# A change to a kernel

A Trainium2 kernel in raw Bass. Each change is traced through the code before it is run; then its result is given, and at the end why.

## The inputs

From the reference program:

~~~python
kernel_name = 'mk_flamingo_gated_d2_seqx_r4_2f54d1'
~~~

The reference program's inputs, by name, type and shape:

~~~text
x: float32 [8, 256, 512]
ctx_2048: float32 [8, 256, 512]
mask_Bx1xSxS_fk0: float32 [8, 1, 256, 256]
g_xattn: float32 [2]
g_ffn: float32 [2]
L0_ffn_gate_w: float32 [64, 512]
L0_ffn_w_gate: float32 [64, 352, 512]
L0_ffn_w_up: float32 [64, 352, 512]
L0_ffn_w_down: float32 [64, 512, 352]
L0_ffn_sh_gate: float32 [704, 512]
L0_ffn_sh_up: float32 [704, 512]
L0_ffn_sh_down: float32 [512, 704]
L1_xattn_Wq: float32 [512, 512]
L1_xattn_Wk: float32 [512, 512]
L1_xattn_Wv: float32 [512, 512]
L1_xattn_Wo: float32 [512, 512]
L1_xattn_gate: float32 [1, 32, 1, 1]
L1_ffn_router_weight: float32 [8, 512]
L1_ffn_router_bias: float32 [8]
L1_ffn_gate_up_proj: float32 [8, 512, 1024]
L1_ffn_gate_up_proj_bias: float32 [8, 1024]
L1_ffn_down_proj: float32 [8, 512, 512]
L1_ffn_down_proj_bias: float32 [8, 512]
~~~

## The kernel

This version passes the check below. Parts that the changes do not touch are left out, as marked.

~~~python
import concourse.bass as bass
from concourse import mybir
from contextlib import ExitStack
F32 = mybir.dt.float32
U32 = mybir.dt.uint32
F32R = mybir.dt.float32r
ALU = mybir.AluOpType
ACT = mybir.ActivationFunctionType
AX = mybir.AxisListType
ds = bass.ds
P = 128
B, S, D = 8, 256, 512
T = B * S
TT = T // P
ST = S // P
# ... lines 16 to 19 left out
CT = CAP // P
# ... lines 21 to 27 left out
NTOK = 512
NH, HD = 32, 16
E1, I1, K1 = 8, 512, 2
JT = 3
JC = JT * P
# ... lines 33 to 38 left out
class Serial:
    def __init__(self, eng, sem, base, steps):
        self.eng, self.sem, self.base, self.steps, self.n = eng, sem, base, steps, 0
    def __call__(self, ins):
        self.n += 1
        ins.then_inc(self.sem, 1)
        self.eng.wait_ge(self.sem, self.base + self.n)
    def later(self, ins):
        self.n += 1
        ins.then_inc(self.sem, 1)
    def all(self):
        self.eng.wait_ge(self.sem, self.base + self.n)
    def close(self):
        assert self.n == self.steps, self.n
class Phase:
# ... lines 54 to 58 left out
    def ps(self, name, shape):
        return self.ctx.enter_context(self.nc.psum_tensor(self.prefix + name, shape, F32))
# ... lines 61 to 71 left out
def row(x, i):
    return x[:, ds(i, 1), :].rearrange("p o d -> p (o d)")
# ... lines 74 to 78 left out
ROW_STATS = 2 * TT
# ... lines 80 to 86 left out
        ph = Phase(nc, ctx, "i_")
# ... lines 88 to 108 left out
def layer0_attention(nc, t, d):
    scale = D ** -0.5
    with ExitStack() as ctx:
        ph = Phase(nc, ctx, "a_")
# ... lines 113 to 125 left out
        stats_ready, rstd_ready, q_ready, score_ready, bias_ready, prob_ready = ph.sems(
            "stats_ready rstd_ready q_ready score_ready bias_ready prob_ready")
        ctx_scaled, out_ready, x_added, batch_done, dve_step, pool_step, zero_ready = ph.sems(
# ... lines 129 to 146 left out
        def _(dve):
# ... lines 148 to 150 left out
            steps = 2 * DC
            with dve.Fori(0, B // 2) as j:
                for p in range(2):
# ... lines 154 to 168 left out
                    for s in range(ST):
                        dve.wait_ge(out_ready, ST * b + s + 1)
                        xs = row(t.x, ST * b + s)
# ... lines 172 to 190 left out
        def _(pe):
            pe.sem_inc(x_added, ST)
            with pe.Fori(0, B // 2) as j:
                for p in range(2):
# ... lines 195 to 197 left out
                    for e in range(DC):
                        for s in range(ST):
                            mm = pe.matmul(score[e][:, :], cn[p][:, s, e * P:(e + 1) * P], q[p][:, s, :], start=(s == 0), stop=(s == ST - 1))
                        mm.then_inc(score_ready, 1)
                    for s in range(ST):
                        pe.wait_ge(x_added, ST * b + s + 1)
                        for e in range(DC):
                            if s == 0:
                                pe.wait_ge(ctx_scaled, DC * b + e + 1)
                            mm = pe.matmul(out[s][:, :], cts[p][:, e, s * P:(s + 1) * P], prob[p][:, e, :], start=(e == 0), stop=(e == DC - 1))
                        mm.then_inc(out_ready, 1)
def transposed_tile(pe, psum, src, t):
    for c in range(DC):
        mm = pe.transpose(psum[:, c * P:(c + 1) * P], src[:, c * P:(c + 1) * P], t.ident[:, :])
# ... lines 212 to 230 left out
def route_and_share(nc, t, d):
    W = E0 + 2
    NF = len(FTS)
    NS = NTOK // P
    with ExitStack() as ctx:
        ph = Phase(nc, ctx, "r_")
# ... lines 237 to 269 left out
        exp_asked, exp_ready, chosen_ready, counted, placed, loads_ready, routed, dve_step, pool_step = ph.sems(
            "exp_asked exp_ready chosen_ready counted placed loads_ready routed dve_step pool_step")
        addr_ready, staged, tiles_staged, gate_done, up_done, silu_ready, h_ready, out_done, x_added = ph.sems(
# ... lines 273 to 311 left out
        def _(act):
            def copy_tile(i, p):
# ... lines 314 to 316 left out
                act.activation(xts[p][:, :], tp[p][:, :], ACT.Copy).then_inc(xts_ready, 1)
            def copy_logits(i, p):
                act.wait_ge(logit_ready, 2 + i + 1)
                act.activation(row(logit, i), lg[p][:, 0:E0], ACT.Copy).then_inc(logit_out, 1)
# ... lines 321 to 329 left out
            act.activation(logit[:, :, :], logit[:, :, :], ACT.Exp).then_inc(exp_ready, 1)
# ... lines 331 to 337 left out
        def _(dve):
            row_stats(dve, Serial(dve, dve_step, 0, ROW_STATS), t, stats6)
            dve.sem_inc(stats_ready, 1)
            dve.wait_ge(rstd_ready, 1)
            with dve.Fori(0, TT // 2) as j:
                for p in range(2):
# ... lines 344 to 346 left out
                    dve.tensor_scalar(xns[p][:, :], row(t.x, i), t.mv_at(i, 0), t.rstd_at(i), ALU.subtract, ALU.mult).then_inc(xn_ready, 1)
            dve.sem_inc(h_ready, 2)
            dve.sem_inc(x_added, 2)
            def hidden(n, k):
# ... lines 351 to 354 left out
                dve.tensor_tensor(h[0:m, k, :], sg[k % 2][0:m, :], pu[k % 2][0:m, :], ALU.mult).then_inc(h_ready, 1)
            def add(n, s):
                dve.wait_ge(out_done, n * NS + s + 1)
                xs = row(t.x, n * NS + s)
                dve.scalar_tensor_tensor(out=xs, in0=po[s % 2][:, :], scalar=t.gates[:, 1:2], in1=xs,
                                         op0=ALU.mult, op1=ALU.add).then_inc(x_added, 1)
# ... lines 361 to 366 left out
            dve.wait_ge(exp_ready, 1)
# ... lines 368 to 380 left out
            for i in range(1, TT + 1):
                ins = dve.tensor_tensor(chosen_before[:, i, :], chosen_before[:, i - 1, :], chosen[:, i - 1, :], ALU.add)
# ... lines 383 to 396 left out
            dve.sem_inc(placed, 1)
# ... lines 398 to 426 left out
        def _(pe):
            pe.sem_inc(tp_ready, 2)
            pe.sem_inc(logit_ready, 2)
# ... lines 430 to 434 left out
            def logits(i, p, first=False):
# ... lines 436 to 438 left out
                for c in range(DC):
                    mm = pe.matmul(lg[p][:, 0:E0], xts[p][:, c * P:(c + 1) * P], gate_wt[:, c, :], start=(c == 0), stop=(c == DC - 1))
                mm.then_inc(logit_ready, 1)
# ... lines 442 to 453 left out
            def up(n, k):
                f, m = FTS[k]
                pe.wait_ge(h_ready, n * NF + k + 1)
                for w, psum, done in ((wg, pg, gate_done), (wu, pu, up_done)):
                    for c in range(DC):
                        mm = pe.matmul(psum[k % 2][0:m, :], w[:, c, f:f + m], t.xt[:, c, ds(n * NTOK, NTOK)], start=(c == 0), stop=(c == DC - 1))
                    mm.then_inc(done, 1)
            def down(n):
                pe.wait_ge(h_ready, n * NF + NF + 2)
                for s in range(NS):
                    pe.wait_ge(x_added, n * NS + s + 1)
                    for k, (f, m) in enumerate(FTS):
                        mm = pe.matmul(po[s % 2][:, :], h[0:m, k, s * P:(s + 1) * P], wd[0:m, k, :], start=(k == 0), stop=(k == NF - 1))
                    mm.then_inc(out_done, 1)
# ... lines 468 to 473 left out
            for i in range(0, TT, TT // 2):
                pe.matmul(count[:, i:i + TT // 2, :], t.before[:, :], chosen[:, i:i + TT // 2, :], start=True, stop=False)
                mm = pe.matmul(count[:, i:i + TT // 2, :], t.ones[:, :], chosen_before[:, i:i + TT // 2, :], start=False, stop=True)
            mm.then_inc(counted, 1)
# ... lines 478 to 485 left out
def experts(nc, t, d):
    with ExitStack() as ctx:
        ph = Phase(nc, ctx, "e_")
        NF = len(FT0)
# ... lines 490 to 492 left out
        xs = [ph.sb(f"xs{p}", [P, CT, D]) for p in range(2)]
# ... lines 494 to 497 left out
        tp = [ph.ps(f"tp{p}", [P, D]) for p in range(2)]
        pg = [ph.ps(f"pg{p}", [P, D]) for p in range(2)]
        pu = [ph.ps(f"pu{p}", [P, D]) for p in range(2)]
        po = [ph.ps(f"po{p}", [P, D]) for p in range(2)]
# ... lines 502 to 516 left out
        def _(sp):
            with sp.Fori(0, E0 // 2) as j:
# ... lines 519 to 526 left out
        def _(pool):
            pool.sem_inc(tp_ready, 2 * CT)
            with pool.Fori(0, E0 // 2) as j:
                for p in range(2):
                    e = 2 * j + p
                    def body(n):
                        pool.wait_ge(tp_ready, CT * (e + 1))
                        pool.dma_start(xs[p][:, 0:n, :], d["slots"][ds(e * CAP, n * P), :].rearrange("(s p) d -> p s d", p=P)).then_inc(xs_in[p], 16)
                    by_load(pool, e, body)
        @block.scalar
        def _(act):
            def copy_rows(e, p):
                def body(n):
                    for s in range(n):
                        u = CT * e + s
                        act.wait_ge(tp_ready, 2 * CT + u + 1)
                        act.activation(xt[p][:, :, s * P:(s + 1) * P], tp[(CT * p + s) % 2][:, :].rearrange("p (c s) -> p c s", c=DC),
                                       ACT.Copy).then_inc(xt_ready, rest(n, s))
# ... lines 545 to 560 left out
            with act.Fori(0, E0 // 2 - 1) as j:
# ... lines 562 to 573 left out
        def _(dve):
            dve.sem_inc(h_ready, 2)
            dve.sem_inc(eo_ready, 2)
            def hidden_and_out(j, p, first=False):
                e = 2 * j + p
                def body(n):
                    for k, (f, m) in enumerate(FT0):
# ... lines 581 to 584 left out
                        dve.tensor_tensor(h[p][0:m, k, 0:n * P], sg[q][0:m, 0:n * P], pu[q][0:m, 0:n * P], ALU.mult).then_inc(h_ready, 1)
                    if not first:
# ... lines 587 to 591 left out
            for p in range(2):
                hidden_and_out(0, p, first=True)
            with dve.Fori(1, E0 // 2) as j:
# ... lines 595 to 597 left out
        def _(pe):
            pe.sem_inc(out_done, 2 * CT)
            pe.sem_inc(xt_ready, 2)
            def transposes(j, e, p):
                def body(n):
                    pe.wait_ge(xs_in[p], 16 * (j + 1))
                    for s in range(n):
                        pe.wait_ge(xt_ready, CT * e + s + 1)
                        transposed_tile(pe, tp[(CT * p + s) % 2], xs[p][:, s, :], t).then_inc(tp_ready, rest(n, s))
                by_load(pe, e, body)
            def up(j, e, p):
                def body(n):
                    pe.wait_ge(weights_in[p], 16 * (2 + NF) * (j + 1))
                    pe.wait_ge(xt_ready, 2 + CT * (e + 1))
                    for k, (f, m) in enumerate(FT0):
# ... lines 613 to 615 left out
                        for c in range(DC):
                            mm = pe.matmul(pg[q][0:m, 0:n * P], wg[p][:, c, f:f + m], xt[p][:, c, 0:n * P], start=(c == 0), stop=(c == DC - 1))
                        mm.then_inc(gate_done, 1)
                        for c in range(DC):
                            mm = pe.matmul(pu[q][0:m, 0:n * P], wu[p][:, c, f:f + m], xt[p][:, c, 0:n * P], start=(c == 0), stop=(c == DC - 1))
                        mm.then_inc(up_done, 1)
                by_load(pe, e, body)
            def down(e, p):
                def body(n):
                    pe.wait_ge(h_ready, 2 + NF * (e + 1))
                    for s in range(n):
                        pe.wait_ge(eo_ready, CT * e + s + 1)
                        for k, (f, m) in enumerate(FT0):
                            mm = pe.matmul(po[(CT * p + s) % 2][:, :], h[p][0:m, k, s * P:(s + 1) * P], wd[p][0:m, k, :], start=(k == 0), stop=(k == NF - 1))
                        mm.then_inc(out_done, rest(n, s))
                by_load(pe, e, body)
            transposes(0, 0, 0)
            with pe.Fori(0, E0 // 2 - 1) as j:
# ... lines 634 to 644 left out
def combine(nc, t, d, prefix, choices):
    with ExitStack() as ctx:
        ph = Phase(nc, ctx, prefix)
# ... lines 648 to 655 left out
        def _(pool):
            pool.tensor_scalar(low[:, :, :], t.addr[:, :, :], 1.0, None, ALU.max).then_inc(addr_ready, 1)
            pool.wait_ge(addr_ready, 1)
            pool.tensor_scalar(addr_f[:, :, :], low[:, :, :], -1.0, None, ALU.add).then_inc(addr_ready, 1)
            pool.wait_ge(addr_ready, 2)
            with pool.Fori(0, TT // 2) as j:
                for p in range(2):
                    i = 2 * j + p
                    pool.wait_ge(y_used, choices * (i + 1))
                    pool.tensor_copy(frm[p][:, :], row(addr_f, i)).then_inc(staged, 1)
                    pool.wait_ge(staged, i + 1)
                    pool.sem_inc(tiles_staged, 1)
# ... lines 668 to 672 left out
        def _(dve):
            dve.sem_inc(y_used, 2 * choices)
            with dve.Fori(0, TT // 2) as j:
                for p in range(2):
                    i = 2 * j + p
                    dve.wait_ge(gathered[p], 16 * choices * (j + 1))
                    for k in range(choices):
                        xs = row(t.x, i)
                        w = t.weight[:, ds(i, 1), k:k + 1].rearrange("p o k -> p (o k)")
                        dve.scalar_tensor_tensor(out=xs, in0=y[p][:, k, :], scalar=w, in1=xs, op0=ALU.mult, op1=ALU.add).then_inc(y_used, 1)
# ... lines 683 to 685 left out
        ph = Phase(nc, ctx, "m_")
# ... lines 687 to 693 left out
            layer0_attention(nc, t, d)
            route_and_share(nc, t, d)
        experts(nc, t, d)
        combine(nc, t, d, "c_", K0)
def layer1_attention(nc, t, d):
    NU = ST * NH // 2
    NM = NH // 8
# ... lines 701 to 706 stand in the diff
    with ExitStack() as ctx:
        ph = Phase(nc, ctx, "q_")
        stats6 = ph.sb("stats6", [P, TT, 6])
        wq = ph.sb("wq", [P, DC, D])
        wk = ph.sb("wk", [P, DC, D])
        wv = ph.sb("wv", [P, DC, D])
        wo = ph.sb("wo", [P, NG, D])
        rope = ph.sb("rope", [P, 2, S])
        rep = ph.sb("rep", [P, 2, 2, 4, P], F32R)
        head_gate = ph.sb("head_gate", [P, NH // 2, 4])
        mask = ph.sb("mask", [P, ST, S])
        cxt = ph.sb("cxt", [P, DC, S])
        qs = ph.sb("qs", [P, NH // 2, S], F32R)
        ks = ph.sb("ks", [P, NH // 2, 2 * S], F32R)
        vv = ph.sb("vv", [P, KT, NH, HD])
        masked = ph.sb("masked", [P, 2, 2, S])
# ... lines 723 to 725 left out
        total = [ph.sb(f"total{p}", [P, 4]) for p in range(2)]
        share = [ph.sb(f"share{p}", [P, 4]) for p in range(2)]
        norm = [ph.sb(f"norm{p}", [P, 4]) for p in range(2)]
        prob = [ph.sb(f"prob{p}", [P, 2, 2 * S]) for p in range(NP)]
        probt, probt_at = [], []
        for p in range(2):
            probt_at.append(nc.sbuf_base)
            probt.append(ph.sb(f"probt{p}", [P, 4, KT, S]))
        turned, straight = ([x[:, k, :, :] for x in probt] for k in range(2))
        part_bytes = NM * S * 4
        high, low = ([nc.alloc_sbuf_tensor_at(f"q_{name}{p}", [P, NM, S], F32R, offset=probt_at[p] + k * part_bytes) for p in range(2)]
                     for name, k in (("high", 2), ("low", 3)))
        ots = ph.sb("ots", [P, NG, S])
# ... lines 739 to 746 stand in the diff
            "q_done k_done ak_done v_done av_done q_turned k_turned q_split k_split ak_high ak_split v_ready")
        rep_in, rep_ready, stack_done, stacked_act, stacked_dve = ph.sems("rep_in rep_ready stack_done stacked_act stacked_dve")
        score_ready, mask_used, top_ready, exp_ready, norm_ready, prob_ready, tps_ready, probt0_ready, probt1_ready, value_done = ph.sems(
            "score_ready mask_used top_ready exp_ready norm_ready prob_ready tps_ready probt0_ready probt1_ready value_done")
        ot_copied, out_ready, x_added, dve_step, pool_step, norm_seen, dve_seen = ph.sems("ot_copied out_ready x_added dve_step pool_step norm_seen dve_seen")
        block = ctx.enter_context(nc.Block())
        def stack_tiles(c):
            kind, m, a = c // 8, c // 4 % 2 * 2, c % 4
            dst = (qs[:, :, :], ks[:, :, 0:S], ks[:, :, S:2 * S])[kind]
            return kind, m, a, dst[:, 4 * m + a:4 * m + a + 5:4, :]
        def unit(u):
            g, s, pr = u // 4, u // 2 % 2, u % 2
            return g, s, pr, 2 * g + pr
        def value_parts(i):
            v = i - LT - 4
            if v == NU - 4:
                return [(NG - 1, n) for n in range(KT)]
            return [(v // 4, v % 4)] if 0 <= v < NU - 4 else []
        @block.sync
        def _(sp):
            for w, n in ((wq, "wq"), (wk, "wk"), (wv, "wv")):
                sp.dma_start(w[:, :, :], d[n].rearrange("(c p) n -> p c n", p=P)).then_inc(weights_in, 16)
            sp.dma_start(wo[:, :, :], d["wo"]).then_inc(weights_in, 16)
            sp.dma_start(rope[:, :, :], d["rope"]).then_inc(weights_in, 16)
            sp.dma_start(probt[0][:, 0:2, :, :].rearrange("p a k s -> p (a k s)"), d["rep"]).then_inc(rep_in, 16)
            sp.dma_start(head_gate[:, :, :], d["head_gate"]).then_inc(weights_in, 16)
            def load(b):
                sp.dma_start(cxt[:, :, :], d["ctx_t"][ds(b, 1), :, :].rearrange("o (c p) s -> p (o c) s", p=P)).then_inc(ctx_in, 16)
# ... lines 775 to 778 left out
            with sp.Fori(1, B) as b:
# ... lines 780 to 784 left out
        def _(pool):
            pool.wait_ge(stats_ready, 1)
            row_rstd(pool, Serial(pool, pool_step, 0, 2), t)
            pool.sem_inc(rstd_ready, 1)
            with pool.Fori(0, B) as b:
                for u in range(NU):
                    pool.wait_ge(norm_ready, b * NU + u + 1)
                    pool.sem_inc(norm_seen, 1)
                    for k in range(4):
                        half = prob[u % NP][:, k % 2, (k // 2) * S:(k // 2 + 1) * S]
                        pool.tensor_scalar(half, half, norm[u % 2][:, k:k + 1], 1.0, ALU.mult, ALU.mult).then_inc(prob_ready, 1)
        @block.scalar
        def _(act):
            act.wait_ge(weights_in, 6 * 16)
            act.activation(head_gate[:, :, 2:4], head_gate[:, :, 2:4], ACT.Tanh).then_inc(gates_ready, 1)
            def prologue(b):
                for s in range(ST):
# ... lines 802 to 808 stand in the diff
                def values(k):
                    act.activation(vv[:, k, :, :], score[1 - k // ST][:, k % ST, :].rearrange("p (h d) -> p h d", d=HD), ACT.Copy).then_inc(v_ready, 1)
                for c in range(0, 8, 2):
                    stack(c)
                act.wait_ge(ak_done, b + 1)
                act.wait_ge(stack_done, NR * b + 8)
                act.activation(high[0][:, :, :], score[0][:, :, :].rearrange("p a (m s) -> p (a m) s", s=S), ACT.Copy).then_inc(ak_high, 1)
                act.wait_ge(v_done, b + 1)
                for k in range(ST):
                    values(k)
                for c in range(8, 16, 2):
                    stack(c)
                act.wait_ge(av_done, b + 1)
                for k in range(ST, KT):
                    values(k)
                for c in range(16, NR, 2):
                    stack(c)
                for i in range(NU + LT + 2):
                    if i == NU + LT - 1:
                        if not last:
                            prologue(b + 1)
                    v = i - LT
                    if 0 <= v < NU:
                        act.wait_ge(tps_ready, b * NU + v + 1)
                        g, s, pr, pair = unit(v)
                        if g >= 2 and v % 4 == 0:
                            act.wait_ge(value_done, b * NG + g - 1)
                        act.activation(probt[g % 2][:, 2 * pr + 1, :, s * P:(s + 1) * P], tps[:, 1, :].rearrange("p (n q) -> p n q", q=P), ACT.Copy).then_inc(probt1_ready, 1)
                    if i < NU:
                        act.wait_ge(top_ready, b * NU + i + 1)
                        if i >= NP:
                            act.wait_ge(tps_ready, b * NU + i - NP + 1)
                        for k in range(4):
                            src = masked[:, i % 2, k, :] if k < 2 else score[i % 2][:, k - 2, S:2 * S]
                            act.activation(prob[i % NP][:, k % 2, (k // 2) * S:(k // 2 + 1) * S], src, ACT.Exp,
                                           bias=ntop[i % 2][:, k:k + 1], accum_out=total[i % 2][:, k:k + 1]).then_inc(exp_ready, 1)
# ... lines 845 to 852 stand in the diff
        def _(dve):
            row_stats(dve, Serial(dve, dve_step, 0, ROW_STATS), t, stats6)
            dve.sem_inc(stats_ready, 1)
            dve.wait_ge(gates_ready, 1)
            step = Serial(dve, dve_step, ROW_STATS, 1)
            step(dve.memset(head_gate[:, :, 0:2], 1.0))
            dve.wait_ge(rep_in, 16)
            dve.tensor_copy(rep[:, :, :, :, :].rearrange("p a b c q -> p (a b c q)"), probt[0][:, 0:2, :, :].rearrange("p a k s -> p (a k s)")).then_inc(rep_ready, 1)
            dve.wait_ge(rep_ready, 1)
            dve.wait_ge(rstd_ready, 1)
            steps = 2 * 4 + 4 * NU
            def normalise(b):
                for s in range(ST):
                    dve.tensor_scalar(xns[:, s, :], row(t.x, ST * b + s), t.mv_at(ST * b + s, 0), t.rstd_at(ST * b + s),
                                      ALU.subtract, ALU.mult).then_inc(xn_ready, 1)
            def rotary(b, step):
                for n, done, raw_read, split in ((0, q_done, q_turned, q_split), (1, k_done, k_turned, k_split)):
                    dve.wait_ge(done, b + 1)
                    raw = score[n][:, :, :].rearrange("p a (m s) -> p (a m) s", s=S)
                    cos = rope[:, 0, :].unsqueeze(1).to_broadcast([P, NM, S])
                    sin = rope[:, 1, :].unsqueeze(1).to_broadcast([P, NM, S])
                    dve.sem_inc(dve_seen, 1)
                    step(dve.stream_shuffle(turned[n].rearrange("p m s -> p (m s)"), score[n][:, :, :].rearrange("p a f -> p (a f)"), SWAP))
                    dve.tensor_tensor(straight[n], raw, cos, ALU.mult).then_inc(raw_read, 1)
                    step(dve.tensor_tensor(turned[n], turned[n], sin, ALU.mult))
                    step(dve.tensor_tensor(straight[n], straight[n], turned[n], ALU.add))
                    step(dve.tensor_copy(high[n][:, :, :], straight[n]))
                    dve.tensor_tensor(low[n][:, :, :], straight[n], high[n][:, :, :].bitcast(F32), ALU.subtract).then_inc(split, 1)
            normalise(0)
# ... lines 882 to 889 stand in the diff
                for c in range(1, 8, 2):
                    stack(c)
                dve.wait_ge(ak_high, b + 1)
                dve.tensor_tensor(low[0][:, :, :], score[0][:, :, :].rearrange("p a (m s) -> p (a m) s", s=S), high[0][:, :, :].bitcast(F32), ALU.subtract).then_inc(ak_split, 1)
                for c in range(9, NR, 2):
                    stack(c)
                dve.wait_ge(mask_in, 16 * (b + 1))
                step(dve.tensor_scalar(mask[:, :, :], mask[:, :, :], FMIN, None, ALU.max))
                for i in range(NU + LT):
                    if i < NU:
                        g, s, pr, pair = unit(i)
# ... lines 901 to 906 stand in the diff
                                                           scalar=FMIN, op0=ALU.add, op1=ALU.max, accum_out=top[:, k:k + 1])
                            if i == NU - 1 and k == 1:
                                ins.then_inc(mask_used, 1)
# ... lines 910 to 928 stand in the diff
                    v = i - LT
                    if 0 <= v < NU:
                        dve.wait_ge(tps_ready, b * NU + v + 1)
                        g, s, pr, pair = unit(v)
# ... lines 933 to 950 stand in the diff
            def heads_by_position(psum, w, x):
                for m in range(NM):
                    for c in range(DC):
                        mm = pe.matmul(psum[:, m // 2, (m % 2) * S:(m % 2 + 1) * S], w[:, c, m * P:(m + 1) * P], x[:, c, :], start=(c == 0), stop=(c == DC - 1))
                return mm
            def positions_by_head(psum, w, x):
                for s in range(ST):
                    for c in range(DC):
                        mm = pe.matmul(psum[:, s, :], x[:, c, s * P:(s + 1) * P], w[:, c, :], start=(c == 0), stop=(c == DC - 1))
                return mm
            def turn(b):
                for s in range(ST):
                    pe.wait_ge(xn_ready, ST * b + s + 1)
                    transposed_tile(pe, score[1][:, s, :], xns[:, s, :], t).then_inc(xtp_ready, 1)
# ... lines 965 to 975 stand in the diff
                            pe.wait_ge((stacked_act, stacked_dve)[c % 2], NR // 2 * b + c // 2 - 1)
                        _, m, a, _ = stack_tiles(c)
                        n = kind % 2
                        pe.matmul(ring[c % 4], rep[:, min(kind, 1), 0, a, :], high[n][:, m:m + 2, :].rearrange("p m s -> p (m s)"), start=True, stop=False)
                        pe.matmul(ring[c % 4], rep[:, min(kind, 1), 1, a, :], low[n][:, m:m + 2, :].rearrange("p m s -> p (m s)"), start=False, stop=True).then_inc(stack_done, 1)
                pe.wait_ge(q_turned, b + 1)
# ... lines 982 to 988 stand in the diff
                pe.wait_ge(k_split, b + 1)
                stack(1)
                pe.wait_ge(ak_split, b + 1)
                positions_by_head(score[0], wv, cxt).then_inc(av_done, 1)
                stack(2)
                pe.wait_ge(stacked_act, NR // 2 * (b + 1))
                pe.wait_ge(stacked_dve, NR // 2 * (b + 1))
                pe.wait_ge(v_ready, KT * (b + 1))
                for i in range(NU + LT + 1):
                    if i < NU:
                        g, s, pr, pair = unit(i)
                        if i >= 2:
                            pe.wait_ge(exp_ready, 4 * (b * NU + i - 1))
                        for k in range(2):
                            mm = pe.matmul(score[i % 2][:, k, :], qs[64 * k:64 * k + 64, pair, s * P:(s + 1) * P], ks[64 * k:64 * k + 64, pair, :], start=True, stop=True)
                        mm.then_inc(score_ready, 1)
                    if i == NU + LT - 1 and not last:
                        turn(b + 1)
                    v = i - LT
                    if 0 <= v < NU:
                        pe.wait_ge(prob_ready, 4 * (b * NU + v + 1))
                        if v >= 1:
                            pe.wait_ge(probt0_ready, b * NU + v)
                            pe.wait_ge(probt1_ready, b * NU + v)
# ... lines 1013 to 1018 stand in the diff
                            pe.wait_ge(probt1_ready, b * NU + 4 * g + 4)
# ... lines 1020 to 1026 stand in the diff
                        q_product(b + 1)
# ... lines 1028 to 1040 stand in the diff
        t.addr = ph.sb("addr", [P, TT, 8])
        t.weight = ph.sb("weight", [P, TT, K1])
        t.mix = ph.sb("mix", [P, TT, E1])
        t.job_expert = ph.sb("job_expert", [P, NJ], U32)
        t.jobs = ph.sb("jobs", [P, 4], U32)
        with ExitStack() as inner:
            ph = Phase(nc, inner, "u_")
# ... lines 1048 to 1051 left out
def route1(nc, t, d):
    W = E1 + 8 - K1
    with ExitStack() as ctx:
        ph = Phase(nc, ctx, "w_")
# ... lines 1056 to 1070 left out
        total = ph.sb("total", [P, TT])
# ... lines 1072 to 1078 left out
        tp = [ph.ps(f"tp{p}", [P, D]) for p in range(2)]
        lg = [ph.ps(f"lg{p}", [P, D]) for p in range(2)]
        counts = ph.ps("counts", [P, D])
# ... lines 1082 to 1085 left out
        exp_asked, exp_ready, mix_ready, chosen_ready, counted, dve_step, pool_step = ph.sems(
            "exp_asked exp_ready mix_ready chosen_ready counted dve_step pool_step")
# ... lines 1088 to 1098 left out
        def _(pool):
            pool.sem_inc(xn_copied, 2)
            pool.wait_ge(stats_ready, 1)
            row_rstd(pool, Serial(pool, pool_step, 0, 2), t)
            pool.sem_inc(rstd_ready, 1)
            with pool.Fori(0, TT // 2) as j:
                for p in range(2):
                    i = 2 * j + p
                    pool.wait_ge(xn_ready, i + 1)
                    pool.tensor_copy(row(t.xn, i), xns[p][:, :]).then_inc(xn_copied, 1)
        @block.scalar
        def _(act):
            def copy_tile(i, p):
                act.wait_ge(tp_ready, 2 + i + 1)
                act.wait_ge(logit_ready, i + 1)
                act.activation(xts[p][:, :], tp[p][:, :], ACT.Copy).then_inc(xts_ready, 1)
            def copy_logits(i, p):
                act.wait_ge(logit_ready, 2 + i + 1)
                act.activation(logit[:, ds(i, 1), 0:E1].rearrange("p o e -> p (o e)"), lg[p][:, 0:E1], ACT.Copy).then_inc(logit_out, 1)
            copy_tile(0, 0)
            with act.Fori(0, TT // 2 - 1) as j:
# ... lines 1120 to 1126 left out
            act.activation(expd[:, :, :], expd[:, :, :], ACT.Exp).then_inc(exp_ready, 1)
        @block.vector
        def _(dve):
            row_stats(dve, Serial(dve, dve_step, 0, ROW_STATS), t, stats6)
            dve.sem_inc(stats_ready, 1)
            dve.wait_ge(rstd_ready, 1)
            with dve.Fori(0, TT // 2) as j:
                for p in range(2):
# ... lines 1135 to 1137 left out
                    dve.tensor_scalar(xns[p][:, :], row(t.x, i), t.mv_at(i, 0), t.rstd_at(i), ALU.subtract, ALU.mult).then_inc(xn_ready, 1)
            dve.wait_ge(logit_out, TT)
            dve.wait_ge(weights_in, 5 * 16)
            step = Serial(dve, dve_step, ROW_STATS, 4 + 2 * TT + TT + 3 + 16 + TT + 3 * K1)
            step(dve.tensor_tensor(logit[:, :, 0:E1], logit[:, :, 0:E1], router_b[:, :].unsqueeze(1).to_broadcast([P, TT, E1]), ALU.add))
# ... lines 1143 to 1151 left out
            for i in range(1, TT + 1):
                ins = dve.tensor_tensor(chosen_before[:, i, :], chosen_before[:, i - 1, :], chosen[:, i - 1, :], ALU.add)
# ... lines 1154 to 1157 left out
            dve.wait_ge(exp_ready, 1)
            step(dve.tensor_tensor(expd[:, :, :], expd[:, :, :], chosen[:, :, :], ALU.mult))
            step(dve.reduce_sum(total[:, :], expd[:, :, :], axis=AX.X))
            step(dve.reciprocal(total[:, :], total[:, :]))
            dve.tensor_tensor(t.mix[:, :, :], expd[:, :, :], over(total[:, :]), ALU.mult).then_inc(mix_ready, 1)
# ... lines 1163 to 1166 left out
            step(dve.tensor_tensor(jobs_up_to[:, :, :], jobs_of[:, :].unsqueeze(1).to_broadcast([P, E1, E1]), up_to[:, :, :], ALU.mult))
            step(dve.reduce_sum(job_end[:, :], jobs_up_to[:, :, :], axis=AX.X))
            step(dve.tensor_tensor(slot_base[:, :], job_end[:, :], jobs_of[:, :], ALU.subtract))
            step(dve.tensor_scalar(slot_base[:, :], slot_base[:, :], float(JC), 1.0, ALU.mult, ALU.add))
# ... lines 1171 to 1176 left out
            step(dve.reduce_sum(total[:, 0:2], job_counts[:, :].rearrange("p (j two) -> p two j", two=2), axis=AX.X))
            step(dve.tensor_copy(t.jobs[:, 1:3], total[:, 0:2]))
            step(dve.tensor_tensor(place[:, :, :], count, slot_base[:, :].unsqueeze(1).to_broadcast([P, TT, E1]), ALU.add))
            step(dve.tensor_tensor(place[:, :, :], place[:, :, :], chosen[:, :, :], ALU.mult))
# ... lines 1181 to 1183 left out
            dve.tensor_scalar(expd[:, :, :], t.mix[:, :, :], t.gates[:, 3:4], None, ALU.mult).then_inc(mix_ready, 1)
            dve.wait_ge(mix_ready, 2)
            for k in range(K1):
                slot = over(t.addr[:, :, k])
                step(dve.tensor_tensor(taken[:, :, 0:E1], place[:, :, :], slot, ALU.is_equal))
                step(dve.tensor_tensor(taken[:, :, 0:E1], taken[:, :, 0:E1], expd[:, :, :], ALU.mult))
# ... lines 1190 to 1192 left out
        def _(pe):
            pe.sem_inc(tp_ready, 2)
            pe.sem_inc(logit_ready, 2)
            def turn(i, p, first=False):
                pe.wait_ge(xn_ready, i + 1)
                if not first:
                    pe.wait_ge(xts_ready, i - 1)
                transposed_tile(pe, tp[p], xns[p], t).then_inc(tp_ready, 1)
            def logits(i, p, first=False):
                pe.wait_ge(xts_ready, i + 1)
                if not first:
                    pe.wait_ge(logit_out, i - 1)
                for c in range(DC):
                    mm = pe.matmul(lg[p][:, 0:E1], xts[p][:, c * P:(c + 1) * P], router_t[:, c, :], start=(c == 0), stop=(c == DC - 1))
                mm.then_inc(logit_ready, 1)
            pe.wait_ge(weights_in, 5 * 16)
            turn(0, 0, first=True)
            for i in range(2):
                turn(i + 1, 1 - i, first=(i == 0))
                logits(i, i, first=True)
            with pe.Fori(1, TT // 2 - 1) as j:
# ... lines 1214 to 1223 left out
def experts1(nc, t, d):
    NF = I1 // P
    with ExitStack() as ctx:
        ph = Phase(nc, ctx, "x_")
# ... lines 1228 to 1234 left out
        xs = [ph.sb(f"xs{p}", [P, JT, D]) for p in range(2)]
# ... lines 1236 to 1242 left out
        tp = [ph.ps(f"tp{p}", [P, D]) for p in range(2)]
# ... lines 1244 to 1250 left out
        addr_ready, scattered, down_b_in, mt_ready, mixt_ready, bias_ready, x_added, all_stored, bias_in, tp_ready, xt_ready, gate_done, up_done = ph.sems(
# ... lines 1252 to 1262 left out
        def _(sp):
# ... lines 1264 to 1271 left out
            for p in range(2):
                sp.dma_start(xs[p][:, :, :], slots_of(p)).then_inc(xs_in[p], 16)
            n = job_count(sp)
            with sp.Fori(1, NJ // 2) as j:
                for p in range(2):
                    job = 2 * j + p
                    with sp.If(n > job):
                        e = expert_of(sp, job)
                        sp.wait_ge(tp_ready, JT * (job - 1))
                        sp.dma_start(xs[p][:, :, :], slots_of(job)).then_inc(xs_in[p], 16)
# ... lines 1282 to 1284 left out
        def _(pool):
            pool.tensor_scalar(addr_f[:, :, :], t.addr[:, :, :], -1.0, None, ALU.add).then_inc(addr_ready, 1)
# ... lines 1287 to 1289 left out
            pool.sem_inc(addr_ready, 1)
# ... lines 1291 to 1295 left out
        def _(act):
            n = job_count(act)
            for k in range(DC):
                act.wait_ge(mt_ready, k + 1)
                act.activation(mixt[:, k * D:(k + 1) * D], mt[k][0:E1, :], ACT.Copy).then_inc(mixt_ready, 1)
            def copy_rows(job, p):
                for s in range(JT):
                    act.wait_ge(tp_ready, JT * job + s + 1)
                    act.activation(xt[p][:, :, s * P:(s + 1) * P], tp[(JT * p + s) % 2][:, :].rearrange("p (c s) -> p c s", c=DC),
                                   ACT.Copy).then_inc(xt_ready, 1)
            act.sem_inc(glu_ready, 2)
# ... lines 1307 to 1322 left out
            for p in range(2):
                act.wait_ge(stored[p], 16 * mine[p])
                act.sem_inc(all_stored, 1)
        @block.vector
        def _(dve):
            dve.sem_inc(eo_ready, 2)
            dve.sem_inc(up0_ready, 2)
            n = job_count(dve)
            with dve.Fori(0, TT // 2) as j:
                for p in range(2):
                    i = 2 * j + p
                    dve.wait_ge(bias_ready, i + 1)
                    dve.scalar_tensor_tensor(out=row(t.x, i), in0=po[p][:, :], scalar=t.gates[:, 3:4], in1=row(t.x, i),
                                             op0=ALU.mult, op1=ALU.add).then_inc(x_added, 1)
            dve.wait_ge(bias_in, 16)
            def one_job(job, j, p):
                e = expert_of(dve, job)
                def clamp_gate(k):
                    dve.wait_ge(gate_done, NF * job + k + 1)
                    dve.tensor_scalar(gate[k % 2][:, :], pg[k % 2][:, 0:JC], bgu[:, ds(e, 1), k:k + 1].rearrange("p o k -> p (o k)"),
                                      LIMIT, ALU.add, ALU.min).then_inc(gate_ready, 1)
                def clamp_up(k):
                    u = NF * job + k
                    dve.wait_ge(up_done, u + 1)
                    dve.tensor_scalar(up0[k % 2][:, :], pu[k % 2][:, 0:JC], bgu[:, ds(e, 1), NF + k:NF + k + 1].rearrange("p o k -> p (o k)"),
                                      LIMIT, ALU.add, ALU.min).then_inc(up0_ready, 1)
                    dve.wait_ge(up0_ready, 2 + u + 1)
                    dve.tensor_scalar(up1[k % 2][:, :], up0[k % 2][:, :], -LIMIT, 1.0, ALU.max, ALU.add).then_inc(up1_ready, 1)
                def glu(k):
                    u = NF * job + k
                    dve.wait_ge(sig_ready, u + 1)
                    dve.tensor_tensor(gate[k % 2][:, :], gate[k % 2][:, :], sig[k % 2][:, :], ALU.mult).then_inc(glu_ready, 1)
                    dve.wait_ge(glu_ready, 2 + u + 1)
                    dve.wait_ge(up1_ready, u + 1)
                    dve.tensor_tensor(h[p][:, k, :], gate[k % 2][:, :], up1[k % 2][:, :], ALU.mult).then_inc(h_ready, 1)
# ... lines 1358 to 1376 left out
        def _(pe):
            pe.sem_inc(xt_ready, 2)
            n = job_count(pe)
            def transposes(j, job, p):
                pe.wait_ge(xs_in[p], 16 * (j + 1))
                for s in range(JT):
                    pe.wait_ge(xt_ready, JT * job + s + 1)
                    transposed_tile(pe, tp[(JT * p + s) % 2], xs[p][:, s, :], t).then_inc(tp_ready, 1)
            def up(j, job, p):
                pe.wait_ge(weights_in[p], 32 * (j + 1))
                pe.wait_ge(xt_ready, 2 + JT * (job + 1))
                for k in range(NF):
                    pe.wait_ge(up0_ready, NF * job + k + 1)
                    for half, psum, done in ((0, pg, gate_done), (1, pu, up_done)):
                        for c in range(DC):
                            mm = pe.matmul(psum[k % 2][:, 0:JC], wgu[p][:, c, half, k * P:(k + 1) * P], xt[p][:, c, :], start=(c == 0), stop=(c == DC - 1))
                        mm.then_inc(done, 1)
            def down(job, p):
                pe.wait_ge(h_ready, NF * (job + 1))
                for s in range(JT):
                    pe.wait_ge(eo_ready, JT * job + s + 1)
                    for k in range(NF):
                        mm = pe.matmul(po[(JT * p + s) % 2][:, :], h[p][:, k, s * P:(s + 1) * P], wd[p][:, k, :], start=(k == 0), stop=(k == NF - 1))
                    mm.then_inc(out_done, 1)
            for k in range(DC):
                for i in range(DC * k, DC * (k + 1)):
                    mm = pe.transpose(mt[k][0:E1, (i % DC) * P:(i % DC + 1) * P], t.mix[:, i, :], t.ident[:, :])
                mm.then_inc(mt_ready, 1)
            pe.wait_ge(down_b_in, 16)
            for i in range(TT):
                if i % DC == 0:
                    pe.wait_ge(mixt_ready, i // DC + 1)
                if i >= 2:
                    pe.wait_ge(x_added, i - 1)
                pe.matmul(po[i % 2][:, :], mixt[:, i * P:(i + 1) * P], down_b[:, :], start=True, stop=True).then_inc(bias_ready, 1)
            pe.wait_ge(x_added, TT)
# ... lines 1413 to 1422 left out
def combine_and_store(nc, t, d):
    with ExitStack() as ctx:
        ph = Phase(nc, ctx, "y_")
# ... lines 1426 to 1444 left out
        def _(dve):
            for i in range(TT):
                dve.wait_ge(gathered[i], 16 * K1)
                for k in range(K1):
                    if k:
                        dve.wait_ge(y_added, (K1 - 1) * i + k)
                    ins = dve.scalar_tensor_tensor(out=t.x[:, i, :], in0=y[:, i, k, :], scalar=t.weight[:, i, k:k + 1], in1=t.x[:, i, :],
# ... lines 1452 to 1463 left out
        ph = Phase(nc, ctx, "g_")
# ... lines 1465 to 1470 left out
        t.gates = ph.sb("gates", [P, 4])
        t.ident = ph.sb("ident", [P, P])
        t.before = ph.sb("before", [P, P])
# ... lines 1474 to 1480 left out
def kernel(**inputs):
# ... lines 1482 to 1488 left out
    wo = np.zeros((128, NH // 4, D), np.float32)
# ... lines 1490 to 1504 left out
    head_gate = np.zeros((128, NH // 2, 4), np.float32)
# ... lines 1506 to 1540 left out
~~~

## The check

Each version is built for the chip and then run in the instruction-level simulator with its race detector on. The run must end, and the outputs must be finite and agree with the reference within bounds. A version can fail by a data race, a semaphore race, a deadlock, NaN or inf, wrong values, a read of memory that it has not written, or a refusal by the build. The simulator fills memory that was never written with NaN and refuses most reads of bytes that still belong to an earlier tile.

## Change 1, to the kernel above

~~~diff
--- before.py
+++ after.py
@@ -701,6 +701,7 @@
     NG = NH // 4
     NP = 4
     LT = 3
+    OS = NG // 2
     NR = 3 * NM * 4 // 2
     KT = 2 * ST
     SWAP = [i ^ (HD // 2) for i in range(32)]
@@ -739,8 +740,9 @@
         xt = prob[0][:, :, :].rearrange("p a (c s) -> p (a c) s", s=S)
         score = [ph.ps(f"score{p}", [P, 2, D]) for p in range(2)]
         tps = ph.ps("tps", [P, 2, D])
-        ot = [ph.ps(f"ot{p}", [P, D]) for p in range(2)]
-        ring = [tps[:, 0, :], tps[:, 1, :], ot[0][:, :], ot[1][:, :]]
+        ot = ph.ps("ot", [P, 2, S])
+        out = ph.ps("out", [P, D])
+        ring = [tps[:, 0, :], tps[:, 1, :], ot[:, :, :].rearrange("p a s -> p (a s)"), out[:, :]]
         weights_in, ctx_in, mask_in, gates_ready, stats_ready, rstd_ready, xn_ready, xtp_ready, xt_ready = ph.sems(
             "weights_in ctx_in mask_in gates_ready stats_ready rstd_ready xn_ready xtp_ready xt_ready")
         q_done, k_done, ak_done, v_done, av_done, q_turned, k_turned, q_split, k_split, ak_high, ak_split, v_ready = ph.sems(
@@ -802,7 +804,7 @@
                     act.wait_ge(xtp_ready, ST * b + s + 1)
                     act.activation(xt[:, :, s * P:(s + 1) * P], score[1][:, s, :].rearrange("p (c s) -> p c s", c=DC), ACT.Copy).then_inc(xt_ready, 1)
             prologue(0)
-            def batch(b, last=False):
+            def batch(b, first=False, last=False):
                 def stack(c):
                     act.wait_ge(stack_done, NR * b + c + 1)
                     act.activation(stack_tiles(c)[3], ring[c % 4].rearrange("p (t s) -> p t s", s=S), ACT.Copy).then_inc(stacked_act, 1)
@@ -845,8 +847,9 @@
                     for g, n in value_parts(i - 1):
                         if n == KT - 1:
                             act.wait_ge(value_done, b * NG + g + 1)
-                            act.activation(ots[:, g, :], ot[g % 2][:, 0:S], ACT.Copy).then_inc(ot_copied, 1)
-            with act.Fori(0, B - 1) as b:
+                            act.activation(ots[:, g, :], ot[:, g % 2, :], ACT.Copy).then_inc(ot_copied, 1)
+            batch(0, first=True)
+            with act.Fori(1, B - 1) as b:
                 batch(b)
             batch(B - 1, last=True)
         @block.vector
@@ -882,8 +885,12 @@
             step = Serial(dve, dve_step, ROW_STATS + 1, 8)
             rotary(0, step)
             step.close()
-            def batch(b, last=False):
-                step = Serial(dve, dve_step, ROW_STATS + 1 + 8 + b * steps, steps)
+            def add_output(b, s):
+                dve.wait_ge(out_ready, ST * b + s + 1)
+                xs = row(t.x, ST * b + s)
+                dve.scalar_tensor_tensor(out=xs, in0=out[:, :], scalar=t.gates[:, 2:3], in1=xs, op0=ALU.mult, op1=ALU.add).then_inc(x_added, 1)
+            def batch(b, first=False, last=False):
+                step = Serial(dve, dve_step, ROW_STATS + 1 + 8 + b * steps, steps - 8 if last else steps)
                 def stack(c):
                     dve.wait_ge(stack_done, NR * b + c + 1)
                     dve.tensor_copy(stack_tiles(c)[3], ring[c % 4].rearrange("p (t s) -> p t s", s=S)).then_inc(stacked_dve, 1)
@@ -901,6 +908,8 @@
                         dve.wait_ge(score_ready, b * NU + i + 1)
                         if i >= 2:
                             dve.wait_ge(exp_ready, 4 * (b * NU + i - 1))
+                        if i:
+                            dve.wait_ge(top_ready, b * NU + i)
                         dve.sem_inc(dve_seen, 1)
                         for k in range(2):
                             ins = dve.tensor_tensor_reduce(out=masked[:, i % 2, k, :], in0=score[i % 2][:, k, 0:S], in1=mask[:, s, :], scale=1.0,
@@ -910,19 +919,21 @@
                             else:
                                 step.later(ins)
                         step.later(dve.reduce_max(top[:, 2:4], score[i % 2][:, :, S:2 * S], axis=AX.X))
-                        step.all()
+                    v = i - 1
+                    if 0 <= v < NU:
+                        if v >= 2:
+                            dve.wait_ge(prob_ready, 4 * (b * NU + v - 1))
+                        dve.wait_ge(exp_ready, 4 * (b * NU + v + 1))
+                        step.later(dve.reciprocal(share[v % 2][:, :], total[v % 2][:, :]))
+                    step.all()
+                    if i < NU:
                         if i == NU - 1:
                             dve.wait_ge(mask_used, b + 1)
                         dve.tensor_scalar(ntop[i % 2][:, :], top[:, :], -1.0, None, ALU.mult).then_inc(top_ready, 1)
-                        dve.wait_ge(top_ready, b * NU + i + 1)
-                    v = i - 1
                     if 0 <= v < NU:
-                        g, s, pr, pair = unit(v)
-                        if v >= 2:
-                            dve.wait_ge(prob_ready, 4 * (b * NU + v - 1))
-                        dve.wait_ge(exp_ready, 4 * (b * NU + v + 1))
-                        step(dve.reciprocal(share[v % 2][:, :], total[v % 2][:, :]))
-                        dve.tensor_tensor(norm[v % 2][:, :], share[v % 2][:, :], head_gate[:, pair, :], ALU.mult).then_inc(norm_ready, 1)
+                        dve.tensor_tensor(norm[v % 2][:, :], share[v % 2][:, :], head_gate[:, unit(v)[3], :], ALU.mult).then_inc(norm_ready, 1)
+                    if i == NU - 1:
+                        dve.wait_ge(top_ready, (b + 1) * NU)
                     if v == NU - 1:
                         if not last:
                             normalise(b + 1)
@@ -933,18 +944,17 @@
                         if g >= 2 and v % 4 == 0:
                             dve.wait_ge(value_done, b * NG + g - 1)
                         dve.tensor_copy(probt[g % 2][:, 2 * pr, :, s * P:(s + 1) * P], tps[:, 0, :].rearrange("p (n q) -> p n q", q=P)).then_inc(probt0_ready, 1)
+                    if i in (OS, 2 * OS) and not first:
+                        add_output(b - 1, i // OS - 1)
                 if not last:
                     rotary(b + 1, step)
-                for s in range(ST):
-                    dve.wait_ge(out_ready, ST * b + s + 1)
-                    xs = row(t.x, ST * b + s)
-                    dve.scalar_tensor_tensor(out=xs, in0=tps[:, s, :], scalar=t.gates[:, 2:3], in1=xs, op0=ALU.mult, op1=ALU.add).then_inc(x_added, 1)
-                if last:
-                    step.steps = 4 * NU
                 step.close()
-            with dve.Fori(0, B - 1) as b:
+            batch(0, first=True)
+            with dve.Fori(1, B - 1) as b:
                 batch(b)
             batch(B - 1, last=True)
+            for s in range(ST):
+                add_output(B - 1, s)
         @block.tensor
         def _(pe):
             pe.wait_ge(weights_in, 6 * 16)
@@ -965,11 +975,18 @@
             def q_product(b):
                 pe.wait_ge(xt_ready, ST * b + ST)
                 heads_by_position(score[0], wq, xt).then_inc(q_done, 1)
-            pe.sem_inc(x_added, ST)
             turn(0)
             q_product(0)
             heads_by_position(score[1], wk, xt).then_inc(k_done, 1)
-            def batch(b, last=False):
+            def output_part(b, n):
+                s, g0 = n // OS, 2 * (n % OS)
+                if n == OS:
+                    pe.wait_ge(x_added, ST * b + 1)
+                for g in (g0, g0 + 1):
+                    mm = pe.matmul(out[:, :], ots[:, g, s * P:(s + 1) * P], wo[:, g, :], start=(g == 0), stop=(g == NG - 1))
+                if g == NG - 1:
+                    mm.then_inc(out_ready, 1)
+            def batch(b, first=False, last=False):
                 def stack(kind):
                     for c in range(8 * kind, 8 * kind + 8):
                         if c >= 4:
@@ -982,7 +999,6 @@
                 pe.wait_ge(ctx_in, 16 * (b + 1))
                 heads_by_position(score[0], wk, cxt).then_inc(ak_done, 1)
                 pe.wait_ge(q_split, b + 1)
-                pe.wait_ge(x_added, ST * (b + 1))
                 stack(0)
                 pe.wait_ge(k_turned, b + 1)
                 positions_by_head(score[1], wv, xt).then_inc(v_done, 1)
@@ -1013,6 +1029,10 @@
                         for k in range(2):
                             mm = transposed_tile(pe, tps[:, k, :], prob[v % NP][:, k, :], t)
                         mm.then_inc(tps_ready, 1)
+                    if i < 2 * OS and not first:
+                        output_part(b - 1, i)
+                    if i == 2 * OS + 1 and not first:
+                        pe.wait_ge(x_added, ST * b)
                     for g, n in value_parts(i):
                         if n == 0:
                             pe.wait_ge(probt0_ready, b * NU + 4 * g + 4)
@@ -1020,7 +1040,7 @@
                             if g >= 2:
                                 pe.wait_ge(ot_copied, b * NG + g - 1)
                         for c in range(4):
-                            mm = pe.matmul(ot[g % 2][32 * c:32 * c + HD, 0:S], vv[:, n, 4 * g + c, :], probt[g % 2][:, c, n, :], start=(n == 0), stop=(n == KT - 1))
+                            mm = pe.matmul(ot[32 * c:32 * c + HD, g % 2, :], vv[:, n, 4 * g + c, :], probt[g % 2][:, c, n, :], start=(n == 0), stop=(n == KT - 1))
                         if n == KT - 1:
                             mm.then_inc(value_done, 1)
                     if i == NU + LT - 1 and not last:
@@ -1028,13 +1048,12 @@
                 if not last:
                     heads_by_position(score[1], wk, xt).then_inc(k_done, 1)
                 pe.wait_ge(ot_copied, NG * (b + 1))
-                for s in range(ST):
-                    for g in range(NG):
-                        mm = pe.matmul(tps[:, s, :], ots[:, g, s * P:(s + 1) * P], wo[:, g, :], start=(g == 0), stop=(g == NG - 1))
-                    mm.then_inc(out_ready, 1)
-            with pe.Fori(0, B - 1) as b:
+            batch(0, first=True)
+            with pe.Fori(1, B - 1) as b:
                 batch(b)
             batch(B - 1, last=True)
+            for n in range(2 * OS):
+                output_part(B - 1, n)
 def moe1(nc, t, d):
     with ExitStack() as ctx:
         ph = Phase(nc, ctx, "v_")
~~~

### Trace

1. The diff, hunk by hunk.
 - `OS = NG // 2`: NG=8, so OS=4. Other constants: NU=32, LT=3, KT=4, NP=4, NR=24, NG=8.
 - PSUM: `ot` goes from two [P,512] tiles to one [P,2,256] tile. A new `out` [P,512] is added, and `ring[2]`, `ring[3]` become `ot`, `out`.
 - ACT: batch 0 is peeled. The copy reads `ot[:, g % 2, :]`.
 - DVE: `add_output`, step count `steps - 8` when last, a later `top_ready` wait, and the reciprocal folded in before a shared `step.all()`. Adds fall at i=4 and i=8, one batch late.
 - PE: `pe.sem_inc(x_added, ST)` and the wait before `stack(0)` are removed. `output_part` runs at i=0..7 of the next batch, with `x_added` waits at i=4 and i=9. Value matmuls write `ot[32c:32c+HD, g % 2, :]`.

2. PSUM space. Before: score 4 banks, tps 2, ot 2. Now: score 4, tps 2, ot 2·256·4 = 2048 bytes = 1, out 1. The total is 8 of 8, so it fits. A value matmul output is 256 fp32, inside one bank, at partition 0/32/64/96: legal.

3. Step counts on DVE. Each unit has two masked reductions, one reduce_max and one reciprocal: 4·32=128. Unit 31 with k=1 signals `mask_used` instead (-1), and the mask clamp adds one: 128. Rotary adds 8, giving 136 = `steps`; the last batch has 128 = `steps - 8`. `close()` holds.

4. Is `top` overwritten while its negation still reads it? At i≥1 `dve.wait_ge(top_ready, b * NU + i)` stands before the reductions. After i=31 the wait for `(b + 1) * NU` covers i=0 of the next batch. Closed.

5. Share, total, norm and ntop. Reciprocal v overwrites `share[v % 2]` after `prob_ready` 4(v-1), which follows norm v-2. ACT overwrites `total[v % 2]` at unit v+2 only after `top_ready` v+3, which follows `step.all()` of DVE trip v+1. `norm[v % 2]` is protected by the same `prob_ready`, and `ntop[i % 2]` by `exp_ready` 4(i-1). The norm multiply reads `share` after `step.all()`, the completion wait that the Trainium skill's VectorE page asks for on a same-engine read after write.

6. Does DVE trip i, now waiting for exp of unit i-1 before publishing top i, form a cycle? ACT's exp of i-1 needs `top_ready` i from the previous DVE trip, and `tps_ready` for unit i-4, which PE issues at its trip i-1. That transpose needs norm i-4, from DVE trip i-3. No cycle.

7. `x_added` without its initial 2. Batch b=1: PE at i=0..3 writes `out` with g=0..7, and `out_ready` reaches 1. DVE at i=4 adds, so `x_added` is 1. PE at i=4 waits for `ST * 0 + 1` = 1. DVE i=4 needs score 4, exp of unit 3 and tps unit 1, and what these need of PE is all issued before that wait. PE i=4..7 fills s=1, `out_ready` is 2; DVE i=8 adds, `x_added` is 2. PE i=9 waits for 2·1=2; DVE i=8 needs only PE up to i=8. Batch 7: the values are 13 and 14. The tail: `output_part(7, 4)` waits for 15, produced by the first tail `add_output`; the second gives 16. No deadlock.

8. `out` against `ring[3]`. Stack tiles c=3,7,…,23 are read by DVE. PE waits for `stacked_dve` 12(b+1) before the unit loop, so `output_part` starts after those reads. The next batch's `stack(0)` writes `out` after the i=9 wait, which covers both adds. Closed.

9. The removed `x_added` wait before `stack(0)`. `ring[0]`, `ring[1]` are tps: last read by probt copies of unit 31, and PE waits for `probt0_ready` and `probt1_ready` 32 before group 7. `ring[2]` is ot: PE ends the batch with `ot_copied` 8(b+1). Closed.

10. `ots` reuse. Batch b's ACT copy of group 0 follows `value_done`, from PE trip i=10. The deferred reads are at i≤7, and the i=9 wait follows them. The first deferred read follows `ot_copied` 8b. Closed.

11. Unwritten rows of `ot`. ACT reads all 128 partitions while the matmuls write 16 of each 32. `ring[2]` is the whole bank over both halves, so stack tiles have filled it first. `wo` starts from `np.zeros`; the lines filling it are left out, but the row use is as before.

12. Written bits. `start=(n == 0)` for group g+1 clears bits over the bank, including group g's half. Group g's n=3 has been issued before, since groups run in sequence on PE; group 6 ends at i=34 and group 7 runs at i=35. Clearing bits leaves data. No sum is lost.

13. Who touches the merged `ot` bank at one time? Group 0: parts n=0..3 at PE i=7..10, and `value_done` at i=10. ACT reads `ot[:, 0, :]` in its trip i=11, after the probt1 copy of unit 8 and four exps of unit 11. PE at i=11 starts group 1, n=0, writing `ot[..., 1, :]`. Its waits are `probt0_ready`/`probt1_ready` ≥ 8, met by units 0..7, and `if g >= 2: pe.wait_ge(ot_copied, b * NG + g - 1)`, which does not apply at g=1. Is PE held by ACT otherwise? Score 11 needs exp of unit 9, score 12 exp of unit 10. Transposes at i=11 need prob of unit 8. None of these follows ACT's group 0 copy.

14. For a middle group, g=4: PE i=23 waits for `ot_copied` ≥ 3, the copy of group 2. Group 3's copy, the fourth, is ACT trip 23 and reads half 1, while PE writes half 0. Again nothing orders the pair. Group 7 at i=35 waits for `ot_copied` ≥ 6, leaving group 6's copy free to run beside it.

15. Do disjoint columns save this? The Trainium skill's PSUM page says TensorE writing and ScalarE reading the same bank and 32-partition quadrant at once raise a collision even at disjoint columns. The value matmuls write in all four quadrants and ACT reads all four. The old `ot[0]` and `ot[1]` were separate banks, so `g >= 2` was enough then; it now protects only one half's bytes.

16. Weighing. Counts, deferred adds, ring reuse and deadlock paths close. The remaining fault is the unordered PE write and ACT read in the single `ot` bank, first possible in batch 0 at i=11 and repeated for every adjacent pair of groups. The bytes themselves are disjoint, so values would stay right if only bytes were compared; that is the main doubt. The forecast is a race report for a PSUM bank conflict.

Verdict before the run: it fails with a data race (chance of passing: 36 in 100).

### Result

The version failed with a data race.

~~~text
PsumBankConflict: PSUM bank conflict (core 0): Activation READ(q_ot) and the earlier PE WRITE(q_ot) both use PSUM bank 6, partitions 0-31, and nothing orders them: the earlier instruction is PE instruction #3221 and engine Activation is only synchronized with PE instructions through #3220.
Prior Instruction I-7359 :  PE Matmult wait:S[q_probt1_ready]>=8 out=[dt.float32@q_ot_set+256:[[512, 16], [1, 256]]] in=[dt.float32@q_probt1_set:[[4096, 128], [1, 256]], dt.float32@q_vv_set+64:[[2048, 128], [1, 16]]] start_tensor_calc=True stop_tensor_calc=False tile_size=(128, 32) tile_position=(0, 0) 
Current Instruction I-4082 : ACT Activation wait:S[q_value_done]>=1 out=[dt.float32@q_ots_set:[[2048, 128], [1, 256]]] in=[dt.float32@q_ot_set:[[512, 128], [1, 256]], 0, 1, 0] func=ActivationFunctionType.Copy  update:S[q_ot_copied]++1
~~~

## Trying a fix

Steps 13 to 16 found this: PE matmul #3221, holding `q_probt1_ready` at 8, opens group 1 at `q_ot_set+256`; ACT, whose copy waits for `q_value_done` at 1, is only synchronized through #3220. In one bank, group g must await group g-1's copy: `ot_copied` at `b * NG + g`, from g=1.

~~~diff
--- before.py
+++ after.py
@@ -1038,6 +1038,6 @@
                             pe.wait_ge(probt0_ready, b * NU + 4 * g + 4)
                             pe.wait_ge(probt1_ready, b * NU + 4 * g + 4)
-                            if g >= 2:
-                                pe.wait_ge(ot_copied, b * NG + g - 1)
+                            if g:
+                                pe.wait_ge(ot_copied, b * NG + g)
                         for c in range(4):
                             mm = pe.matmul(ot[32 * c:32 * c + HD, g % 2, :], vv[:, n, 4 * g + c, :], probt[g % 2][:, c, n, :], start=(n == 0), stop=(n == KT - 1))
~~~

Every adjacent pair of groups is now ordered, and group 0 is covered by the batch-end wait. The risk is deadlock: PE trip 4g+7 waits for ACT trip 4g+7. ACT needs that trip's score and transposes, both issued before the wait, and group g-1's end, issued at trip 4g+6. At i=35, `turn` and `q_product` are already issued. No count or space changes; a fault hidden in later batches is the remaining doubt. Chance of passing: 85 in 100.

The patched version passed the check.

The pass confirms that the new wait orders each group's first matmul after the copy of the group before, and that it brings no deadlock in the simulator; the patched version was not run on a chip. It cures the fault. It gives up the overlap of that copy with the next group's first part; the two halves of `ot`, the `out` bank and the deferred adds stay. The printed lines show no other place to mend.

## Why change 1 failed

The deciding rule comes from the Trainium skill's PSUM page: two engines that access one bank and 32-partition quadrant at the same time collide even on disjoint columns. Before the change `ot[0]` and `ot[1]` were two banks, and that made a lag of two groups enough.

The page measures error 1004 and wrong read data, so a chip is harmed whenever the two overlap in time. Whether they overlap there is not run.

The trace in hindsight. The forecast was right, and by the true cause. Step 13 decided it, and steps 14 and 15 generalised it and supplied the bank rule. Recounted and holding: the bank total of 8, step counts 128 and 136, `x_added` waits 13, 14 and 15, and group 7 waiting for 6 copies. The result settles the doubt in step 16: the check goes by bank, not by bytes. Step 11 rested partly on left-out lines for `wo`. The deferred adds and the `out` bank, closed in steps 7 and 8, stand unchanged in the patched version.

To carry over. When two ping-pong PSUM tiles are folded into column halves of one bank and share a 32-partition quadrant, recheck every wait that allowed one engine to access one half while another accessed the other. A lag of two that suited two banks must become a lag of one.
